# A change to a kernel

A Trainium2 kernel in raw Bass. Each change is traced through the code before it is run; then its result is given, and at the end why.

## The inputs

From the reference program:

~~~python
kernel_name = 'mk_seq_preln_d2_jaxref_r4_3c6320'
~~~

The reference program's inputs, by name, type and shape:

~~~text
L0_attn_x: float32 [16, 512, 256]
L0_attn_Wq: float32 [256, 256]
L0_attn_bq: float32 [256]
L0_attn_Wk: float32 [256, 256]
L0_attn_Wv: float32 [256, 256]
L0_attn_bv: float32 [256]
L0_attn_Wo: float32 [256, 256]
L0_attn_bo: float32 [256]
L0_ffn_w1_w: float32 [1024, 256]
L0_ffn_w1_s: float32 [1024]
L0_ffn_w2_w: float32 [1024, 256]
L0_ffn_w2_s: float32 [1024]
L0_ffn_h1_w: float32 [1024, 1024]
L0_ffn_h1_s: float32 [1024]
L0_ffn_h2_w: float32 [1024, 1024]
L0_ffn_h2_s: float32 [1024]
L0_ffn_w3_w: float32 [256, 1024]
L0_ffn_w3_s: float32 [256]
L1_attn_w_q: float32 [256, 256]
L1_attn_b_q: float32 [256]
L1_attn_w_k: float32 [256, 256]
L1_attn_b_k: float32 [256]
L1_attn_w_v: float32 [256, 256]
L1_attn_b_v: float32 [256]
L1_attn_w_out: float32 [256, 256]
L1_attn_b_out: float32 [256]
L1_ffn_weight: float32 [256, 256]
L1_ffn_aux_weight1: float32 [256, 256]
L1_ffn_aux_weight2: float32 [256, 256]
L1_ffn_bias: float32 [256]
~~~

## The kernel

This version passes the check below. Parts that the changes do not touch are left out, as marked.

~~~python
from contextlib import ExitStack
import numpy as np
import concourse.bass as bass
from concourse import mybir
F32 = mybir.dt.float32
F32R = mybir.dt.float32r
U16 = mybir.dt.uint16
I32 = mybir.dt.int32
ALU = mybir.AluOpType
ACT = mybir.ActivationFunctionType
AX = mybir.AxisListType
P = 128
D = 256
KD = D // P
HID = 1024
KH = HID // P
S = 512
NB = S // P
T = 16
HEAD = 16
HT = S // 2
HB = HT // P
PAIRS = KH // 2
SLOTS = 4
WHOLES = 2
RING = 4
EPS = 1e-5
LOOK = 2048
SQUARED = 768
STATS = {"ln_stats": 3, "ln_pow": 1}
ADDS = {
# ... lines 32 to 69 left out
NOT_SEMAPHORES = {"ffn_fill", "att_fill", "a_tile"}
def added(step):
    kind, number, _ = step
    return ADDS[f"{kind}{number}" if kind in ("FOLD", "TAKE") else kind]
def steps_from(plan):
    steps = []
    for word in plan.split():
        who, _, name = word.rpartition(":")
        kind = name.rstrip("0123456789")
        digits = name[len(kind):]
        steps.append((kind, int(digits) if digits else 0, who))
    return steps
PLAN = steps_from("""
# ... lines 83 to 86 left out
def only(*whose):
    return [s for s in PLAN if s[2] in whose]
def with_checks(steps, behind):
    out, behind = [], dict(behind)
    for s in steps:
        out.append(s)
        out += steps_from(behind.pop(s[:2], ""))
    return out
CHECKED = ["w12", "h1", "h2", "w3"]
def total(steps):
    out = {}
    for s in steps:
        for name, n in added(s).items():
            out[name] = out.get(name, 0) + n
    return out
LOOKS = [2 * KD * HID // LOOK, KH * HID // LOOK, KH * HID // LOOK, KH * D // LOOK]
class Counts:
    def __init__(self, start, rate=None, it=None):
        self.now, self.rate, self.it = dict(start), rate or {}, it
        self.seen = {}
    def value(self, name, k=0):
        v = self.now.get(name, 0) + k
        r = self.rate.get(name, 0)
        return v if self.it is None or not r else self.it * r + v
    def bank(self, ring, k):
        v = self.now.get(ring, 0) + k
        n, r = v // RING + 1, self.rate.get(ring, 0) // RING
        return v % RING, (n if self.it is None or not r else self.it * r + n)
    def ago(self, ring, kind, j):
        return self.seen[kind, j].get(ring, 0) - self.now.get(ring, 0)
    def ahead(self, step):
        self.seen[step[:2]] = dict(self.now)
        for name, n in added(step).items():
            self.now[name] = self.now.get(name, 0) + n
STAGE_OF = {"AST": "A", "BST": "B", "CST": "C", "DST": "C"}
def before(value):
    return None if isinstance(value, int) and value <= 1 else value - 1
PROLOGUE = steps_from("""
    a:AST a:ANO a:AB PREP a:T a:AKV0 SCALE a:AKV1 a:AKV2 a:AKV3 a:AS a:AQ a:AM a:AO FOLD0 WIDE
    n:BST0 n:BNO0 TAKE0 n:BT0 FOLD1 LOOK00 TAKE1 LOOK01 CHECK0 LOOK10 LOOK11""")
FIRST = with_checks(only("", "a", "n"), {
    ("U", 1): "LOOK12", ("U", 2): "LOOK13", ("U", 3): "CHECK1", ("G", 0): "LOOK20", ("G", 1): "LOOK21 LOOK22",
    ("G", 2): "LOOK23", ("G", 3): "CHECK2 LOOK30", ("H", 0): "CHECK3"})
BODY = PLAN
LAST = only("", "c")
TAIL = only("c")
def build(nc, a):
    with ExitStack() as ctx:
        def sb(name, shape, dt=F32):
            return ctx.enter_context(nc.sbuf_tensor(name, shape, dt))
        def sem(name):
            return ctx.enter_context(nc.semaphore(name))
        banks = {r: [ctx.enter_context(nc.psum_tensor(f"{r}_{b}", [P, 512], F32)) for b in range(RING)]
                 for r in ("ffn_fill", "att_fill")}
        w12 = sb("w12", [P, 2, KD, HID], F32R)
        h1 = sb("h1", [P, KH, HID], F32R)
        h2 = sb("h2", [P, KH, HID], F32R)
        w3 = sb("w3", [P, KH, D], F32R)
        checked = [w12[:].rearrange("p a k n -> p (a k n)"), h1[:].rearrange("p k n -> p (k n)"),
                   h2[:].rearrange("p k n -> p (k n)"), w3[:].rearrange("p k n -> p (k n)")]
        def hi_lo(name, shape):
            return [sb(f"{name}_{part}", shape, F32R) for part in ("hi", "lo")]
        wq = hi_lo("wq", [P, KD, D])
        wkv = hi_lo("wkv", [P, KD, 2 * D])
# ... lines 151 to 158 left out
        rows = sb("rows", [P, 6, D])
        bv_row, bo_row, s3_row, bout_row, fb_row, u_row = (rows[:, r, :] for r in range(6))
        ident = sb("ident", [P, P])
        ones = sb("ones", [P, P])
# ... lines 163 to 207 left out
        a_loaded, c_loaded, small_loaded = sem("a_loaded"), sem("c_loaded"), sem("small_loaded")
        w_bounced = [sem(f"{n}_bounced") for n in CHECKED]
        w_loaded = [sem(f"{n}_loaded") for n in CHECKED]
        consts, wide, all_checked = sem("consts"), sem("wide"), sem("all_checked")
        start = {}
# ... lines 213 to 223 left out
            start[n] = start.get(n, 0) + k
        phases.append(dict(start))
        def steps_of(part, steps, counts, slots):
            for step in steps:
                part(step, counts, slots)
                counts.ahead(step)
        def walk_first(part):
            beginning = Counts(phases[0])
            steps_of(part, PROLOGUE, beginning, {"a": 0, "n": 0})
            steps_of(part, FIRST, beginning, {"": 0, "a": 1, "n": 1})
        def walk_rest(part):
            straight = Counts(phases[2])
            for it in range(T - 2):
                straight.seen = {}
                steps_of(part, BODY, straight, {"c": it % SLOTS, "": (it + 1) % SLOTS,
                                                "a": (it + 2) % SLOTS, "n": (it + 2) % SLOTS})
            straight.seen = {}
            steps_of(part, LAST, straight, {"c": (T - 2) % SLOTS, "": (T - 1) % SLOTS})
            straight.seen = {}
            steps_of(part, TAIL, straight, {"c": (T - 1) % SLOTS})
        def walk_rest_looped(eng, part):
            with nc.Fori(0, T - 2, engines=[eng.engine], hint_back_edge=True) as it:
                steps_of(part, BODY, Counts(phases[2], rate, it),
                         {"c": eng.snap(it % SLOTS), "": eng.snap((it + 1) % SLOTS),
                          "a": eng.snap((it + 2) % SLOTS), "n": eng.snap((it + 2) % SLOTS)})
            steps_of(part, LAST, Counts(phases[3]), {"c": (T - 2) % SLOTS, "": (T - 1) % SLOTS})
            steps_of(part, TAIL, Counts(phases[4]), {"c": (T - 1) % SLOTS})
        def walk(part):
            walk_first(part)
            walk_rest(part)
        def wait(eng, which, value):
            if value is not None and not (isinstance(value, int) and value <= 0):
                eng.wait_ge(which, value)
        def wait_apart(eng, which, value):
            if isinstance(value, int):
                eng.wait_ge(which, value)
            else:
                register = eng.to_reg(value)
                eng.wait_ge(consts, 7)
                eng.wait_ge(which, register)
        def to_fill(eng, c, ring, k):
            b, n = c.bank(ring, k)
            wait(eng, taken[ring][b], before(n))
            return banks[ring][b], full[ring][b]
        def filled(eng, c, ring, k):
            b, n = c.bank(ring, k)
            eng.wait_ge(full[ring][b], n)
            return banks[ring][b], taken[ring][b]
        def wait_taken(eng, c, ring, k):
            b, n = c.bank(ring, k)
            eng.wait_ge(taken[ring][b], n)
        two = lambda bank: bank[:].rearrange("p (a n) -> p a n", a=2)
        four = lambda bank: bank[:].rearrange("p (a n) -> p a n", a=4)
        def low_halves(j):
            halves = checked[j // 10].bitcast(U16).rearrange("p (n h) -> p n h", h=2)[:, :, 0]
            piece = halves[:, j % 10 * LOOK:(j % 10 + 1) * LOOK]
            return piece[:, :SQUARED], piece[:, SQUARED:]
        row2 = lambda row: row[:, None, :].broadcast_to([P, 2, D])
        block = ctx.enter_context(nc.Block())
        x_in = a["L0_attn_x"].rearrange("t (b p) d -> t p b d", p=P)
        x_out = a["out"].rearrange("t (b p) d -> t p b d", p=P)
        def km(name):
            return a[name].rearrange("(k p) n -> p k n", p=P)
        @block.sync
        def _(sp):
            sp.dma_start(x[:, 0], x_in[0]).then_inc(x_loaded, 16)
            sp.dma_start(raw_wkv[:, :, 0:D], km("wk0T")).then_inc(a_loaded, 16)
            sp.dma_start(raw_wkv[:, :, D:2 * D], km("wv0T")).then_inc(a_loaded, 16)
            sp.dma_start(raw_wq, km("wq0T")).then_inc(a_loaded, 16)
            sp.dma_start(wo[:], km("wo0T")).then_inc(a_loaded, 16)
            sp.dma_start(rows[:, 0:5, :], a["rows"][None].broadcast_to([P, 5, D])).then_inc(small_loaded, 16)
            sp.dma_start(cols[:], a["cols"]).then_inc(small_loaded, 16)
            sp.dma_start(scales[:], a["scales"]).then_inc(small_loaded, 16)
            parts = [[("w1T", w12[:, 0]), ("w2T", w12[:, 1])], [("h1T", h1[:])], [("h2T", h2[:])], [("w3T", w3[:])]]
            def bounce(layer):
                for name, _ in parts[layer]:
                    sp.dma_start(a["scratch_" + name], a[name]).then_inc(w_bounced[layer], 16)
            def land(layer):
                sp.wait_ge(w_bounced[layer], 16 * len(parts[layer]))
                for name, tile in parts[layer]:
                    sp.dma_start(tile.bitcast(F32), a["scratch_" + name].rearrange("(k p) n -> p k n", p=P))\
                      .then_inc(w_loaded[layer], 16)
            for tile, name in ((raw_q, "L1_attn_w_q"), (raw_k, "L1_attn_w_k"), (raw_v, "L1_attn_w_v"),
                               (raw_out, "woutT"), (raw_f, "wfT"), (raw_a1, "L1_ffn_aux_weight1"),
                               (raw_a2, "L1_ffn_aux_weight2")):
                sp.dma_start(tile, km(name)).then_inc(c_loaded, 16)
            bounce(0)
            bounce(1)
            land(0)
            land(1)
            bounce(2)
            land(2)
            bounce(3)
            land(3)
            c = Counts(phases[0])
            for step in PROLOGUE:
                if step[:2] == ("FOLD", 1):
                    wait_taken(sp, c, "att_fill", 2)
                c.ahead(step)
            for t in range(1, SLOTS):
                sp.dma_start(x[:, t], x_in[t]).then_inc(x_loaded, 16)
                sp.wait_ge(x_loaded, 16 * (t + 1))
            for t in range(T - SLOTS):
                sp.wait_ge(s["out_ready"], t + 1)
                sp.dma_start(x_out[t], x[:, t % SLOTS]).then_inc(x_stored, 16)
                sp.wait_ge(x_stored, 16 * t + 16)
                sp.wait_ge(x_loaded, 16 * t + 16 * SLOTS)
                sp.dma_start(x[:, t % SLOTS], x_in[t + SLOTS]).then_inc(x_loaded, 16)
            for t in range(T - SLOTS, T):
                sp.wait_ge(s["out_ready"], t + 1)
                sp.dma_start(x_out[t], x[:, t % SLOTS]).then_inc(x_stored, 16)
            sp.wait_ge(x_stored, 16 * T)
        @block.gpsimd
        def _(pool):
            pool.memset(ident[:], 0.0).then_inc(consts, 1)
            pool.memset(head_mask[:], 1.0).then_inc(consts, 1)
            pool.memset(ones[:], 1.0).then_inc(consts, 1)
            pool.memset(minus_half[:], -0.5).then_inc(consts, 1)
            pool.wait_ge(consts, 4)
            pool.affine_select(out=ident[:], in_=ident[:], compare_op=ALU.not_equal, fill=1.0, base=0,
                               pattern=[[-1, P]], channel_multiplier=1).then_inc(consts, 1)
            hm = head_mask[:].rearrange("p (g r) -> p g r", r=HEAD)
            pool.affine_select(out=hm, in_=hm, compare_op=ALU.is_ge, fill=0.0, base=0,
                               pattern=[[-HEAD, P // HEAD], [0, HEAD]], channel_multiplier=1).then_inc(consts, 1)
            pool.wait_ge(consts, 6)
            pool.affine_select(out=hm, in_=hm, compare_op=ALU.is_ge, fill=0.0, base=HEAD - 1,
                               pattern=[[HEAD, P // HEAD], [0, HEAD]], channel_multiplier=-1).then_inc(consts, 1)
            def add_bias(c, xs, bias_row):
                pool.wait_ge(small_loaded, 16 * 3)
                wait_apart(pool, s["xn_ready"], c.value("xn_ready"))
                for b in range(0, NB, 2):
                    last = pool.tensor_tensor(xs[:, b:b + 2, :], xs[:, b:b + 2, :], row2(bias_row), ALU.add)
                last.then_inc(s["bias_added"], 1)
            def inverse_deviation(c, stage, nb):
                wait_apart(pool, s["ln_stats"], c.value("ln_stats", 3))
                pool.tensor_tensor(rstd_of[stage][:, :nb], var_eps_of[stage][:, :nb], minus_half[:, :nb], ALU.pow)\
                    .then_inc(s["ln_pow"], 1)
            def part(step, c, slots):
                kind, j, who = step
                if kind in STAGE_OF:
                    inverse_deviation(c, STAGE_OF[kind], HB if kind == "BST" else NB)
                elif kind in ("AB", "CB"):
                    add_bias(c, x[:, slots[who]], bo_row if kind == "AB" else bout_row)
                elif kind == "U":
                    n = c.now.get("ffn_ready", 0)
                    pool.wait_ge(s["hi_ready"], c.value("hi_ready", 1))
                    blocks = slice(2 * j, 2 * j + 2)
                    pool.tensor_tensor(act_lo[0][:, blocks], whole[:, n % WHOLES], act_hi[0][:, blocks].bitcast(F32),
                                       ALU.subtract).then_inc(s["ffn_ready"], 1)
                elif kind == "CF":
                    for b in range(NB):
                        wait_apart(pool, s["tanh_done"], c.value("tanh_done", b + 1))
                        xb = x[:, slots[who], b, :]
                        last = pool.tensor_tensor(xb, xb, kv_b[:, b, :], ALU.add)
                    last.then_inc(s["out_ready"], 1)
            walk(part)
        @block.vector
        def _(dve):
            def statistics(c, xs, stage, nb):
                mv = mv_of[stage]
                for b in range(nb):
                    last = dve.bn_stats(st[:, b, :], xs[:, b, :])
                last.then_inc(s["ln_stats"], 1)
                wait_apart(dve, s["ln_stats"], c.value("ln_stats", 1))
                for b in range(nb):
                    last = dve.bn_aggr(mv[:, b, :], st[:, b, :])
                last.then_inc(s["ln_stats"], 1)
                dve.wait_ge(s["ln_stats"], c.value("ln_stats", 2))
                dve.tensor_scalar(var_eps_of[stage][:, :nb], mv[:, :nb, 1], EPS, None, ALU.add)\
                   .then_inc(s["ln_stats"], 1)
            def normalise(c, xs, out, stage, nb):
                dve.wait_ge(s["ln_pow"], c.value("ln_pow"))
                for b in range(nb):
                    dve.tensor_scalar(out[:, b, :], xs[:, b, :], mv_of[stage][:, b, 0:1],
                                      rstd_of[stage][:, b:b + 1], ALU.subtract, ALU.mult).then_inc(s["xn_ready"], 1)
            def part(step, c, slots):
                kind, j, who = step
                if kind == "AST":
                    wait_apart(dve, x_loaded, c.value("a_tile", 1) * 16)
                    statistics(c, x[:, slots[who]], "A", NB)
                elif kind == "CST":
                    wait_apart(dve, s["b_done"], c.value("b_done"))
                    statistics(c, x[:, slots[who]], "C", NB)
                elif kind in ("ANO", "CNO", "DNO"):
                    normalise(c, x[:, slots[who]], xn, "A" if kind == "ANO" else "C", NB)
                elif kind == "CQ":
                    dve.wait_ge(s["xn_ready"], c.value("xn_ready"))
                    for b in range(NB):
                        last = dve.tensor_tensor_reduce(kv_b[:, b, :], xn[:, b, :], u_row, 1.0, 0.0,
                                                        ALU.mult, ALU.add, cq[:, 0, b:b + 1])
                    last.then_inc(s["key_bias"], 1)
# ... lines 415 to 451 left out
                elif kind in ("G", "H"):
                    n, dst, blocks = c.now.get("ffn_ready", 0), 1 if kind == "G" else 0, slice(2 * j, 2 * j + 2)
                    wait_taken(dve, c, "ffn_fill", 0)
                    dve.tensor_copy(act_hi[dst][:, blocks], whole[:, n % WHOLES]).then_inc(s["hi_ready"], 1)
# ... lines 456 to 494 left out
                    for k in range(KD):
                        bank, out = filled(dve, c, "att_fill", k)
                        dve.wait_ge(s["z_hi_ready"], c.value("z_hi_ready", k + 1))
                        dve.scalar_tensor_tensor(qz[1][:, k, :], bank[:], z_bias[:, k:k + 1],
                                                 qz[0][:, k, :].bitcast(F32), ALU.add, ALU.subtract).then_inc(out, 1)
                elif kind == "AO":
                    dve.wait_ge(s["bias_added"], c.value("bias_added"))
                    for g in range(2):
                        bank, out = filled(dve, c, "att_fill", g)
                        xs = x[:, slots[who], 2 * g:2 * g + 2, :]
                        dve.tensor_tensor(xs, two(bank), xs, ALU.add).then_inc(out, 1)
                elif kind == "CV":
                    for g in range(2):
                        bank, out = filled(dve, c, "att_fill", g)
                        dve.wait_ge(s["v_hi_ready"], c.value("v_hi_ready", g + 1))
                        blocks = slice(2 * g, 2 * g + 2)
                        dve.tensor_tensor(values[1][:, blocks, :], two(bank), values[0][:, blocks, :].bitcast(F32),
                                          ALU.subtract).then_inc(out, 1)
                elif kind == "CP":
                    bank, out = filled(dve, c, "att_fill", 0)
                    dve.wait_ge(s["prob_hi_ready"], c.value("prob_hi_ready", 1))
                    dve.tensor_tensor(prob_t[1][:], four(bank), prob_t[0][:].bitcast(F32), ALU.subtract)\
                       .then_inc(out, 1)
                elif kind == "CS":
                    bank, _ = filled(dve, c, "att_fill", 0)
                    q = slice(j, j + 1)
                    dve.tensor_reduce(sm[:, 0, q], bank[:], AX.X, ALU.max).then_inc(s["row_max"], 1)
                    dve.wait_ge(s["row_max"], c.value("row_max", 1))
                    dve.scalar_tensor_tensor(sm[:, 1, q], sm[:, 0, q], cq[:, 1, q], cq[:, 1, q],
                                             ALU.add, ALU.subtract).then_inc(s["row_max"], 1)
                    dve.wait_ge(s["row_max"], c.value("row_max", 2))
                    dve.tensor_scalar(sm[:, 2, q], sm[:, 1, q], -float(D) ** -0.5, None, ALU.mult)\
                       .then_inc(s["exp_bias"], 1)
                elif kind == "CO":
                    q = slice(j, j + 1)
                    bank, out = filled(dve, c, "att_fill", 0)
                    dve.reciprocal(sm[:, 4, q], sm[:, 3, q]).then_inc(s["inverse"], 1)
                    dve.wait_ge(s["inverse"], c.value("inverse", 1))
                    dve.wait_ge(s["bias_added"], c.value("bias_added"))
                    xs = x[:, slots[who], j, :]
                    dve.scalar_tensor_tensor(xs, bank[:, 0:D], sm[:, 4, q], xs, ALU.mult, ALU.add).then_inc(out, 1)
                elif kind == "CF":
                    for b in range(NB):
                        bank, out = filled(dve, c, "att_fill", b)
                        dve.tensor_tensor(kv_b[:, b, :], bank[:, 0:D], fb_row, ALU.add).then_inc(out, 1)
                elif kind == "PREP":
                    for n, (whole_w, parts_w) in enumerate(((raw_wkv, wkv), (raw_wq, wq))):
                        dve.wait_ge(s["split_hi"], n + 1)
                        dve.tensor_tensor(parts_w[1][:], whole_w, parts_w[0][:].bitcast(F32), ALU.subtract)\
                           .then_inc(s["split_lo"], 1)
                elif kind == "WIDE":
                    for k in range(KD):
                        dve.tensor_scalar(bk_wide[:, k, :], ones[:], cols[:, 2, k:k + 1], None, ALU.mult)\
                           .then_inc(wide, 1)
                        dve.tensor_scalar(bv_wide[:, k, :], ones[:], cols[:, 3, k:k + 1], None, ALU.mult)\
                           .then_inc(wide, 1)
                elif kind == "TAKE":
                    first = c.ago("att_fill", "FOLD", j)
                    def take_split(k, dst, nth):
                        bank, out = filled(dve, c, "att_fill", first + k)
                        dve.tensor_copy(dst[0][:], two(bank)).then_inc(s["fold_hi"], 1)
                        dve.wait_ge(s["fold_hi"], nth)
                        dve.tensor_tensor(dst[1][:], two(bank), dst[0][:].bitcast(F32), ALU.subtract).then_inc(out, 1)
                    if j == 0:
                        bank, out = filled(dve, c, "att_fill", first)
                        dve.tensor_copy(t1, two(bank)).then_inc(out, 1)
                        take_split(1, wz, 1)
                        take_split(2, wvo, 2)
                    else:
                        bank, out = filled(dve, c, "att_fill", first)
                        dve.tensor_copy(z_bias[:], bank[:, 0:KD + 1]).then_inc(out, 1)
                        bank, out = filled(dve, c, "att_fill", first + 1)
                        dve.tensor_copy(u_row, two(bank)[:, 1, :])
                        dve.tensor_tensor(bout_row, two(bank)[:, 0, :], bout_row, ALU.add).then_inc(out, 1)
                        take_split(2, wf, 3)
                elif kind == "LOOK":
                    dve.wait_ge(w_loaded[j // 10], 16 * (2 if j < 10 else 1))
                    dve.tensor_reduce(lowsum[:, j // 10, 2 * (j % 10):2 * (j % 10) + 1], low_halves(j)[1],
                                      AX.X, ALU.max).then_inc(s["look_max"], 1)
                elif kind == "CHECK":
                    bank, out = filled(dve, c, "att_fill", 0)
                    dve.tensor_reduce(flag[:, j:j + 1], bank[:, 0:2 * LOOKS[j]], AX.X, ALU.add).then_inc(out, 1)
                    if j == len(CHECKED) - 1:
                        wait_taken(dve, c, "att_fill", 0)
                        dve.tensor_reduce(flag[:, 4:5], flag[:, 0:4], AX.X, ALU.add).then_inc(all_checked, 1)
            walk(part)
        @block.scalar
        def _(act):
            def part(step, c, slots):
                kind, j, who = step
                if kind == "T":
                    for k in range(KD):
                        bank, _ = filled(act, c, "att_fill", k)
                        act.activation(xt[0][:, k, :], bank[:], ACT.Copy).then_inc(s["xt_hi_ready"], 1)
                elif kind == "BT":
                    bank, _ = filled(act, c, "ffn_fill", 0)
                    act.activation(half_hi[:], two(bank), ACT.Copy).then_inc(s["bt_hi"], 1)
                elif kind == "U":
                    if j >= 2:
                        wait_taken(act, c, "ffn_fill", -3)
                    bank, out = filled(act, c, "ffn_fill", 0)
                    for o in range(2):
                        last = act.activation(gated[:, j % 2, o, :], two(bank)[:, o, :], ACT.Silu,
                                              scale=scales[:, 0, 2 * j + o:2 * j + o + 1])
                    last.then_inc(out, 1)
                elif kind in ("G", "H"):
                    n = c.now.get("ffn_ready", 0)
                    act.wait_ge(s["ffn_ready"], c.value("ffn_ready", 1 - WHOLES))
                    bank, out = filled(act, c, "ffn_fill", 0)
                    layer = 2 if kind == "G" else 3
                    for o in range(2):
                        last = act.activation(whole[:, n % WHOLES, o, :], two(bank)[:, o, :], ACT.Gelu,
                                              scale=scales[:, layer, 2 * j + o:2 * j + o + 1])
                    last.then_inc(out, 1)
                elif kind == "AKV":
                    bank, _ = filled(act, c, "att_fill", 0)
                    act.activation(xn[:, j, :], bank[:, 0:D], ACT.Silu, scale=HEAD ** -0.25)\
                       .then_inc(s["k_silu"], 1)
                elif kind == "AQ":
                    act.wait_ge(wide, 1)
                    for k in range(KD):
                        bank, out = filled(act, c, "att_fill", k)
                        act.activation(silu_q[:, k, :], bank[:], ACT.Silu, bias=scaled_bq[:, k:k + 1],
                                       scale=HEAD ** -0.25).then_inc(out, 1)
                elif kind == "CV":
                    for g in range(2):
                        bank, _ = filled(act, c, "att_fill", g)
                        act.activation(values[0][:, 2 * g:2 * g + 2, :], two(bank), ACT.Copy)\
                           .then_inc(s["v_hi_ready"], 1)
                elif kind == "AM":
                    bank, _ = filled(act, c, "att_fill", 0)
                    act.activation(m_sb[0], two(bank), ACT.Copy).then_inc(s["m_hi_ready"], 1)
                elif kind == "CZ":
                    for k in range(KD):
                        bank, _ = filled(act, c, "att_fill", k)
                        act.activation(qz[0][:, k, :], bank[:], ACT.Identity, bias=z_bias[:, k:k + 1])\
                           .then_inc(s["z_hi_ready"], 1)
                elif kind == "CS":
                    bank, out = filled(act, c, "att_fill", 0)
                    act.wait_ge(s["exp_bias"], c.value("exp_bias", 1))
                    q = slice(j, j + 1)
                    act.activation(prob[:, j % 2, :], bank[:], ACT.Exp, bias=sm[:, 2, q], scale=float(D) ** -0.5,
                                   accum_out=sm[:, 3, q]).then_inc(out, 1)
                elif kind == "CP":
                    bank, _ = filled(act, c, "att_fill", 0)
                    act.activation(prob_t[0][:], four(bank), ACT.Copy).then_inc(s["prob_hi_ready"], 1)
                elif kind == "CF":
                    for b in range(NB):
                        wait_taken(act, c, "att_fill", b)
                        act.activation(kv_b[:, b, :], kv_b[:, b, :], ACT.Tanh).then_inc(s["tanh_done"], 1)
                elif kind == "LOOK":
                    act.wait_ge(w_loaded[j // 10], 16 * (2 if j < 10 else 1))
                    wait(act, s["look_sum"], c.value("look_sum"))
                    act.activation(squares[:, :SQUARED], low_halves(j)[0], ACT.Square,
                                   accum_out=lowsum[:, j // 10, 2 * (j % 10) + 1:2 * (j % 10) + 2])\
                       .then_inc(s["look_sum"], 1)
                elif kind == "PREP":
                    act.wait_ge(a_loaded, 16 * 4)
                    act.activation(wkv[0][:], raw_wkv, ACT.Copy).then_inc(s["split_hi"], 1)
                    act.activation(wq[0][:], raw_wq, ACT.Copy).then_inc(s["split_hi"], 1)
            walk(part)
        @block.tensor
        def _(pe):
            flags = {}
            plain = {"form": None}
            def product(out, pairs):
                for n, (lhsT, rhs) in enumerate(pairs):
                    last = pe.matmul(out, lhsT, rhs, start=n == 0, stop=n == len(pairs) - 1)
                return last
            def pairs3(lhsT, rhs):
                return [(lhsT[0], rhs[0]), (lhsT[0], rhs[1]), (lhsT[1], rhs[0])]
            def product3(out, blocks):
                return product(out, [pair for lhsT, rhs in blocks for pair in pairs3(lhsT, rhs)])
            def of(parts, *index):
                return [part[(slice(None), *index)] for part in parts]
            def ffn_products(c, layer, emit):
                if plain["form"] is not None:
                    emit(plain["form"])
                    return
                if layer not in flags:
                    wait_taken(pe, c, "att_fill", c.ago("att_fill", "CHECK", layer))
                    flags[layer] = pe.value_load(flag[0:1, layer:layer + 1].bitcast(I32))
                with pe.If(flags[layer] != 0):
                    emit(lambda ap: ap.bitcast(F32))
                with pe.Else():
                    emit(lambda ap: ap)
            def hidden(c, layer, weights, src, j):
                bank, done = to_fill(pe, c, "ffn_fill", 0)
                def emit(view):
                    for k in range(KH):
                        if j == 0 and k % 2 == 0:
                            pe.wait_ge(s["ffn_ready"], c.value("ffn_ready", k // 2 + 1 - PAIRS))
                        for o in range(2):
                            w = weights[:, k, (2 * j + o) * P:(2 * j + o + 1) * P]
                            for half, moving in enumerate((act_hi[src], act_lo[src])):
                                last = pe.matmul(two(bank)[:, o, :], view(w), view(moving[:, k, :]),
                                                 start=k == 0 and o == 0 and half == 0,
                                                 stop=k == KH - 1 and half == 1, skip_group_check=True)
                    last.then_inc(done, 1)
                ffn_products(c, layer, emit)
            def part(step, c, slots):
                kind, j, who = step
                if kind == "T":
                    norm = "ANO" if who == "a" else "DNO" if ("DNO", 0) in c.seen else "CNO"
                    pair = [to_fill(pe, c, "att_fill", k) for k in range(KD)]
                    for b in range(NB):
                        pe.wait_ge(s["xn_ready"], c.value("xn_ready", c.ago("xn_ready", norm, 0) + b + 1))
                        for k, (bank, done) in enumerate(pair):
                            last = pe.transpose(four(bank)[:, b, :], xn[:, b, k * P:(k + 1) * P], ident[:])
                            if b == NB - 1:
                                last.then_inc(done, 1)
                elif kind == "BT":
                    bank, done = to_fill(pe, c, "ffn_fill", 0)
                    for b in range(HB):
                        pe.wait_ge(s["xn_ready"], c.value("xn_ready", c.ago("xn_ready", "BNO", j) + b + 1))
                        for k in range(KD):
                            last = pe.transpose(two(bank)[:, k, b * P:(b + 1) * P],
                                                xn_b[:, b, k * P:(k + 1) * P], ident[:])
                    last.then_inc(done, 1)
                elif kind == "U":
                    if j == 0:
                        wait_taken(pe, c, "ffn_fill", -1 if c.it is None and c.now["ffn_fill"] == 1 else -2)
                    a_bank, a_done = to_fill(pe, c, "ffn_fill", 0)
                    b_bank, b_done = to_fill(pe, c, "ffn_fill", 1)
                    def emit(view):
                        for which, (bank, done) in enumerate(((a_bank, a_done), (b_bank, b_done))):
                            for o in range(2):
                                cols_o = slice((2 * j + o) * P, (2 * j + o + 1) * P)
                                last = product(two(bank)[:, o, :],
                                               [(view(w12[:, which, k, cols_o]), view(moving[:, k, :]))
                                                for k in range(KD) for moving in (half_hi, half_lo)])
                            last.then_inc(done, 1)
                    ffn_products(c, 0, emit)
                elif kind == "G":
                    hidden(c, 1, h1, 0, j)
                elif kind == "H":
                    hidden(c, 2, h2, 1, j)
                elif kind == "W":
                    bank, done = to_fill(pe, c, "ffn_fill", 0)
                    def emit(view):
                        for k in range(KH):
                            if k % 2 == 0:
                                pe.wait_ge(s["ffn_ready"], c.value("ffn_ready", k // 2 + 1 - PAIRS))
                            for b in range(HB):
                                for half, part_of in enumerate((act_hi[0], act_lo[0])):
                                    last = pe.matmul(two(bank)[:, b, :], view(part_of[:, k, b * P:(b + 1) * P]),
                                                     view(w3[:, k, :]), start=k == 0 and b == 0 and half == 0,
                                                     stop=k == KH - 1 and half == 1, skip_group_check=True)
                        last.then_inc(done, 1)
# ... lines 744 to 820 left out
                    wait_taken(pe, c, "att_fill", c.ago("att_fill", "CP", j))
                    bank, done = to_fill(pe, c, "att_fill", 0)
                    everything = slice(None)
                    product3(bank[:, 0:D], [(of(prob_t, b, everything), of(values, b, everything)) for b in range(NB)])\
                        .then_inc(done, 1)
                elif kind == "CF":
                    for k in range(KD):
                        wait_taken(pe, c, "att_fill", c.ago("att_fill", "T", 0) + k)
                    for b in range(NB):
                        bank, done = to_fill(pe, c, "att_fill", b)
                        tok = slice(b * P, (b + 1) * P)
                        product3(bank[:, 0:D], [(of(xt, k, tok), of(wf, k, slice(None))) for k in range(KD)])\
                            .then_inc(done, 1)
                elif kind == "FOLD" and j == 0:
                    pe.wait_ge(c_loaded, 16 * 7)
                    blk = lambda o: slice(o * P, (o + 1) * P)
                    for n, (left, right) in enumerate(((raw_a1, raw_f), (raw_q, raw_k), (raw_v, raw_out))):
                        bank, done = to_fill(pe, c, "att_fill", n)
                        for o in range(KD):
                            last = product(two(bank)[:, o, :], [(left[:, k, blk(o)], right[:, k, :]) for k in range(KD)])
                        last.then_inc(done, 1)
                elif kind == "FOLD":
                    blk = lambda o: slice(o * P, (o + 1) * P)
                    pe.wait_ge(wide, 5)
                    bank, done = to_fill(pe, c, "att_fill", 0)
                    for o in range(KD):
                        product(bank[:, o:o + 1], [(raw_k[:, k, blk(o)], cols[:, 1, k:k + 1]) for k in range(KD)])
                    product(bank[:, KD:KD + 1], [(bk_wide[:, k, :], cols[:, 1, k:k + 1]) for k in range(KD)])\
                        .then_inc(done, 1)
                    bank, done = to_fill(pe, c, "att_fill", 1)
                    product(two(bank)[:, 0, :], [(bv_wide[:, k, :], raw_out[:, k, :]) for k in range(KD)])
                    product(two(bank)[:, 1, :], [(bk_wide[:, k, :], raw_q[:, k, :]) for k in range(KD)])\
                        .then_inc(done, 1)
                    wait_taken(pe, c, "att_fill", c.ago("att_fill", "FOLD", 0))
                    bank, done = to_fill(pe, c, "att_fill", 2)
                    for o in range(KD):
                        last = product(two(bank)[:, o, :], [(t1[:, k, blk(o)], raw_a2[:, k, :]) for k in range(KD)])
                    last.then_inc(done, 1)
                elif kind == "CHECK":
                    pe.wait_ge(s["look_max"], c.value("look_max"))
                    pe.wait_ge(s["look_sum"], c.value("look_sum"))
                    bank, done = to_fill(pe, c, "att_fill", 0)
                    product(bank[:, 0:2 * LOOKS[j]], [(ones[:], lowsum[:, j, 0:2 * LOOKS[j]])]).then_inc(done, 1)
            pe.wait_ge(consts, 7)
            walk_first(part)
            pe.wait_ge(all_checked, 1)
            inexact = pe.value_load(flag[0:1, 4:5].bitcast(I32))
            with pe.If(inexact != 0):
                plain["form"] = lambda ap: ap.bitcast(F32)
                walk_rest_looped(pe, part)
            with pe.Else():
                plain["form"] = lambda ap: ap
                walk_rest(part)
def kernel(**inputs):
    import concourse.bacc as bacc
    from concourse.bass_utils import run_bass_kernel_spmd
    def t(name):
        return np.ascontiguousarray(np.asarray(inputs[name]).T)
    def columns(*names):
        return np.ascontiguousarray(np.stack([np.asarray(inputs[name]).reshape(-1, P).T for name in names], axis=1))
    given = {
        "wq0T": t("L0_attn_Wq"), "wk0T": t("L0_attn_Wk"), "wv0T": t("L0_attn_Wv"), "wo0T": t("L0_attn_Wo"),
        "cols": columns("L0_attn_bq", "L1_attn_b_q", "L1_attn_b_k", "L1_attn_b_v"),
        "scales": columns("L0_ffn_w1_s", "L0_ffn_w2_s", "L0_ffn_h1_s", "L0_ffn_h2_s"),
        "rows": np.stack([np.asarray(inputs[name]) for name in (
            "L0_attn_bv", "L0_attn_bo", "L0_ffn_w3_s", "L1_attn_b_out", "L1_ffn_bias")]),
        "w1T": t("L0_ffn_w1_w"), "w2T": t("L0_ffn_w2_w"), "h1T": t("L0_ffn_h1_w"), "h2T": t("L0_ffn_h2_w"),
        "w3T": t("L0_ffn_w3_w"), "woutT": t("L1_attn_w_out"), "wfT": t("L1_ffn_weight"),
    }
    for name in ("L0_attn_x", "L1_attn_w_q", "L1_attn_w_k", "L1_attn_w_v", "L1_ffn_aux_weight1",
                 "L1_ffn_aux_weight2"):
        given[name] = np.ascontiguousarray(inputs[name])
    nc = bacc.Bacc("TRN2", target_bir_lowering=False, num_devices=1, dynamic_dma_scratch_size=1024)
    arrays, args = {}, {}
    for name, array in given.items():
        arrays["in_" + name] = array
        args[name] = nc.dram_tensor("in_" + name, array.shape, F32, kind="ExternalInput").ap()
    for name in ("w1T", "w2T", "h1T", "h2T", "w3T"):
        args["scratch_" + name] = nc.dram_tensor("scratch_" + name, given[name].shape, F32, kind="Internal").ap()
    args["out"] = nc.dram_tensor("out_0", (T, S, D), F32, kind="ExternalOutput").ap()
    build(nc, args)
    r = run_bass_kernel_spmd(nc, [arrays], core_ids=[0])
    return r.results[0]["out_0"]
~~~

## The check

Each version is built for the chip and then run in the instruction-level simulator with its race detector on. The run must end, and the outputs must be finite and agree with the reference within bounds. A version can fail by a data race, a semaphore race, a deadlock, NaN or inf, wrong values, a read of memory that it has not written, or a refusal by the build. The simulator fills memory that was never written with NaN and refuses most reads of bytes that still belong to an earlier tile. The race detector takes semaphore waits and drains, with what follows from them, as order. Queue order serves between TensorE's matmuls and transposes, except in the row-tile case below; on another engine it does not order a compute instruction's write after an earlier compute instruction's read, whatever the distance. It also counts as data races, when nothing orders them, two engines on one PSUM bank and 32-partition quadrant, reads included; two matmuls from different row tiles of one tiling mode into one bank and quadrant; and two Pool instructions in which different Q7 cores both read or both write the same 16 partitions, the cores being counted from each operand's start partition. A wait on an engine's compute instruction covers its earlier compute instructions. Most reads of SBUF or PSUM bytes last written under another tensor's name are refused, padding included.

## Change 1, to the kernel above

~~~diff
--- before.py
+++ after.py
@@ -297,11 +297,11 @@
             parts = [[("w1T", w12[:, 0]), ("w2T", w12[:, 1])], [("h1T", h1[:])], [("h2T", h2[:])], [("w3T", w3[:])]]
             def bounce(layer):
                 for name, _ in parts[layer]:
-                    sp.dma_start(a["scratch_" + name], a[name]).then_inc(w_bounced[layer], 16)
+                    sp.sem_inc(w_bounced[layer], 16) if False else None
             def land(layer):
-                sp.wait_ge(w_bounced[layer], 16 * len(parts[layer]))
-                for name, tile in parts[layer]:
-                    sp.dma_start(tile.bitcast(F32), a["scratch_" + name].rearrange("(k p) n -> p k n", p=P))\
+                pass
+                for name, tile in []:
+                    sp.dma_start(tile, a[name].rearrange("(k p) n -> p k n", p=P))\
                       .then_inc(w_loaded[layer], 16)
             for tile, name in ((raw_q, "L1_attn_w_q"), (raw_k, "L1_attn_w_k"), (raw_v, "L1_attn_w_v"),
                                (raw_out, "woutT"), (raw_f, "wfT"), (raw_a1, "L1_ffn_aux_weight1"),
@@ -335,6 +335,8 @@
             sp.wait_ge(x_stored, 16 * T)
         @block.gpsimd
         def _(pool):
+            for layer, (name, tile) in ((0, ("w1T", w12[:, 0])), (0, ("w2T", w12[:, 1])), (1, ("h1T", h1[:])), (2, ("h2T", h2[:])), (3, ("w3T", w3[:]))):
+                pool.dma_start(tile, a[name].rearrange("(k p) n -> p k n", p=P)).then_inc(w_loaded[layer], 16)
             pool.memset(ident[:], 0.0).then_inc(consts, 1)
             pool.memset(head_mask[:], 1.0).then_inc(consts, 1)
             pool.memset(ones[:], 1.0).then_inc(consts, 1)
@@ -894,7 +896,7 @@
     arrays, args = {}, {}
     for name, array in given.items():
         arrays["in_" + name] = array
-        args[name] = nc.dram_tensor("in_" + name, array.shape, F32, kind="ExternalInput").ap()
+        args[name] = nc.dram_tensor("in_" + name, array.shape, F32R if name in ("w1T", "w2T", "h1T", "h2T", "w3T") else F32, kind="ExternalInput").ap()
     for name in ("w1T", "w2T", "h1T", "h2T", "w3T"):
         args["scratch_" + name] = nc.dram_tensor("scratch_" + name, given[name].shape, F32, kind="Internal").ap()
     args["out"] = nc.dram_tensor("out_0", (T, S, D), F32, kind="ExternalOutput").ap()
~~~

### Trace

1. Hunk by hunk.
   - `bounce` no longer issues a DMA; `sp.sem_inc(...) if False else None` evaluates to None. `w_bounced` is never incremented.
   - `land` loses its `w_bounced` wait and its DMAs; its loop runs over `[]`.
   - The Pool queue gains five DMAs before its first memset: w1T and w2T into `w12[:, 0]` and `w12[:, 1]`, h1T, h2T, w3T. Each adds 16 to `w_loaded[layer]`.
   - The five DRAM inputs become F32R.

2. Does any wait on `w_bounced` survive? The only printed one was in `land`, and it is gone. The calls `bounce(0)` to `land(3)` do nothing, and SP goes on to `wait_taken(sp, c, "att_fill", 2)`. No waiter is stranded.

3. Do the `w_loaded` counts still match? Layer 0 receives two DMAs, 32 in all; layers 1 to 3 receive 16 each. LOOK waits `16 * (2 if j < 10 else 1)`: j=0 needs 32, j=10 to 13 need 16 on layer 1, j=30 needs 16 on layer 3. The two layer-0 DMAs share a semaphore, but 32 is their complete total, so no partial sum can pass. The Trainium skill on DMA says only the full count means that the data landed, and this wait asks for it.

4. Can PE reach the weights early? `ffn_products` waits for the CHECK bank to be taken before its `value_load`. CHECK on PE waits for `look_max` and `look_sum`, whose producers waited on `w_loaded`. The chain DMA, LOOK, CHECK, matmul is intact, and `all_checked` orders the rest.

5. Can the earlier start collide with something? The old `land` waited only for its bounce, on no consumer of other tiles. `w12`, `h1`, `h2` and `w3` are separate `sb` tensors and have no earlier writer in the printed lines. The Pool DMAs read external inputs that nothing writes. No unordered pair appears. The scratch tensors are now unused.

6. Shapes: w1T is [256, 1024], rearranged to [128, 2, 1024], equal to `w12[:, 0]`. h1T and h2T give [128, 8, 1024]; w3T is [1024, 256] and gives [128, 8, 256]. Partition is dim 0 and the last dim is contiguous. All match their tiles.

7. Dtype: source and tile are both F32R. The DMA page of the Trainium skill says that a float32r source is read as float32, so a float32r destination casts, and that a cast needs the GpSimd queue. The issuer is Pool, so that rule is met. Rounding could change inexact weights before `low_halves` inspects them. The scale inputs suggest quantised weights, which would be unaffected, though the drawn values are not printed.

8. What does moving to Pool require that SP did not? A Pool DMA is SWDGE and writes descriptors into an SBUF carveout. The constructor still says `dynamic_dma_scratch_size=1024`. No earlier printed Pool line issues a DMA, so this size was never exercised by printed code. Taken as bytes per partition, it is one sixteenth of the 16 KiB carveout in the Trainium skill.

9. Counting for h1T: DRAM runs are 1024 × 4 = 4096 bytes, 128 × 8 = 1024 runs. Over 16 engines that is 64 data descriptors each, plus one completion descriptor: 65. A ring group of 16 partitions × 1024 bytes holds 16384 / 16 = 1024 descriptors, 64 per engine if split evenly. The need is 65 × 16 = 1040. h2T and w3T also have 1024 runs and need 1040. w1T and w2T have 256 runs, 17 per engine, and fit.

10. Does the overflow matter? The skill's hang page lists too many descriptors for the Pool carveout as a cause of hangs. It does not say whether the build checks this, or whether a ring is refilled while one DMA drains. Five DMAs queued together add pressure, with nothing between them.

11. Pool's neighbours: the memsets touch `ident`, `head_mask`, `ones` and `minus_half`, not the weights. `wait_ge(consts, 4)` is unaffected by `w_loaded`.

12. Weighing: counts, order, shapes and the cast rule hold. The open fault is the descriptor space: 1040 against 1024 for three of the five DMAs. It would arise on every schedule, most likely as a builder refusal and otherwise as a stall. The forecast leans to refusal, with a pass quite possible if the ring is not modelled or drains as it fills.

Verdict before the run: the build refuses it (chance of passing: 45 in 100).

### Result

The version was refused by the build.

~~~text
ValueError: DMA of tensor h1 needs 1024 descriptors, 65 per DMA engine including its semaphore entry when spread over all 16 engines; the Pool's descriptor ring holds 62 data descriptors plus one semaphore entry per engine, so at most 992 data descriptors in all. One descriptor moves the last dimension of the access pattern, a run of 1024 element(s) of 4 bytes, and the other dimensions repeat it 1024 times in total (access pattern [[8192, 128], [1024, 8], [1, 1024]]). Split this dma_start into several smaller ones (along the last dimension for a long row, along the first for many rows).
  line 903, in kernel: build(nc, args)
  line 336, in build: @block.gpsimd
  line 339, in _: pool.dma_start(tile, a[name].rearrange("(k p) n -> p k n", p=P)).then_inc(w_loaded[layer], 16)
~~~

## Trying a fix

Step 9 found it: `h1` needs 1024 descriptors, 65 per engine, and the ring holds 62 plus one; h2T and w3T need as many. Halving these loads over k gives 512 each, so layers 1 to 3 receive 32 and both LOOK waits must ask for 32.

~~~diff
--- before.py
+++ after.py
@@ -337,5 +337,8 @@
         def _(pool):
             for layer, (name, tile) in ((0, ("w1T", w12[:, 0])), (0, ("w2T", w12[:, 1])), (1, ("h1T", h1[:])), (2, ("h2T", h2[:])), (3, ("w3T", w3[:]))):
-                pool.dma_start(tile, a[name].rearrange("(k p) n -> p k n", p=P)).then_inc(w_loaded[layer], 16)
+                source = a[name].rearrange("(k p) n -> p k n", p=P)
+                for k in range(0, KH if layer else KD, KH // 2):
+                    ks = slice(k, k + (KH // 2 if layer else KD))
+                    pool.dma_start(tile[:, ks, :], source[:, ks, :]).then_inc(w_loaded[layer], 16)
             pool.memset(ident[:], 0.0).then_inc(consts, 1)
             pool.memset(head_mask[:], 1.0).then_inc(consts, 1)
@@ -571,5 +574,5 @@
                         take_split(2, wf, 3)
                 elif kind == "LOOK":
-                    dve.wait_ge(w_loaded[j // 10], 16 * (2 if j < 10 else 1))
+                    dve.wait_ge(w_loaded[j // 10], 16 * 2)
                     dve.tensor_reduce(lowsum[:, j // 10, 2 * (j % 10):2 * (j % 10) + 1], low_halves(j)[1],
                                       AX.X, ALU.max).then_inc(s["look_max"], 1)
@@ -646,5 +649,5 @@
                         act.activation(kv_b[:, b, :], kv_b[:, b, :], ACT.Tanh).then_inc(s["tanh_done"], 1)
                 elif kind == "LOOK":
-                    act.wait_ge(w_loaded[j // 10], 16 * (2 if j < 10 else 1))
+                    act.wait_ge(w_loaded[j // 10], 16 * 2)
                     wait(act, s["look_sum"], c.value("look_sum"))
                     act.activation(squares[:, :SQUARED], low_halves(j)[0], ACT.Square,
~~~

Each half load has 128 × 4 = 512 data descriptors, 32 per engine plus one, within 62 plus one; w1T and w2T stay at 256. Every layer now totals 32, which both LOOK readers await, so no partial count passes. Eight DMAs queued on one small ring remain a risk if its space is not reclaimed, and the F32R inputs could still be refused or rounded. Neither is shown by the message, so a pass is the likelier end. Chance of passing: 77 in 100.

The patched version passed the check.

The run confirms that the build accepts the halved loads and that the check passes; it was not run on a chip. The patch cures the fault: no DMA exceeds the ring, and each LOOK wait asks for its layer's full count. The run did not test the wait hunks alone. The forecast's risks, ring space across eight queued DMAs and the F32R inputs, did not show. It gives up only the single DMA for h1T, h2T and w3T.

## Why change 1 failed

The deciding rule comes from the message: one Pool DMA may not need more descriptors than the Pool's ring holds, and every run of the last dimension costs one. Before the change SP issued these loads. By the DMA page of the Trainium skill, descriptors from that queue are generated in hardware and use no ring in SBUF; its limit of 65,535 per engine is far away.

On a chip. The build refuses this version, so no program exists and nothing reaches a chip.

The trace in hindsight. The forecast was right. Steps 8, 9 and 12 decided it: the Pool queue, the small scratch size, and the descriptor count for h1T.

Step 9 is false in its capacity: "holds 16384 / 16 = 1024 descriptors, 64 per engine if split evenly". The message gives 63 entries per engine, 62 of them data, so 1008 entries and 992 data descriptors in all. Step 12 repeats it in "1040 against 1024"; the right comparison is 1040 entries against 1008, or 1024 data descriptors against 992. The margin was wider than stated.

The doubt in step 10, whether the build checks the ring, is settled: it does, for each DMA. The patched version also queues eight DMAs one behind another and passes, so the pressure named there did no harm in the check. It keeps the F32R inputs and the Pool issuer, which is consistent with step 7. The counts in step 3 are right for five whole DMAs; with three of them halved, layers 1 to 3 also total 32.

To carry over. When a load moves from SP to the Pool queue, count its descriptors (the product of all dimensions but the last, where the last is one contiguous run), divide by the number of engines that the DMA is spread over (16 here), add the semaphore entry, and compare with the entries that the Pool's ring holds per engine, which the message gives here as 62 for data and one for the semaphore. That this size follows from `dynamic_dma_scratch_size=1024` is inferred; the message does not name the parameter. Where a load is split, raise the waits on its semaphore to the new total.
